# A change to a kernel

A Trainium2 kernel in raw Bass. Each change is traced through the code before it is run; then its result is given, and at the end why.

## The inputs

From the reference program:

~~~python
kernel_name = 'mk_adj_preln_d2_adj_r2_2b9f6e'
~~~

The reference program's inputs, by name, type and shape:

~~~text
x: float32 [3327, 256]
adj: float32 [3327, 3327]
L0_gnn_W_sa: float32 [256, 256]
L0_gnn_a_sa: float32 [1, 512]
L0_gnn_W_gcnb: float32 [256, 256]
L0_gnn_b_gcnb: float32 [256]
L0_gnn_Wa: float32 [1, 512]
L0_gnn_ba: float32 [1]
L0_gnn_Wb: float32 [1, 512]
L0_gnn_bb: float32 [1]
L1_gnn_W: float32 [256, 256]
L1_gnn_b: float32 [256]
~~~

## The kernel

This version passes the check below. Parts that the changes do not touch are left out, as marked.

~~~python
from contextlib import ExitStack
import concourse.bass as bass
from concourse import mybir
F32 = mybir.dt.float32
F16 = mybir.dt.float16
BF16 = mybir.dt.bfloat16
U32 = mybir.dt.uint32
ALU = mybir.AluOpType
ACT = mybir.ActivationFunctionType
P = 128
QUAD = 32
LN_EPS = 1e-5
SUM_EPS = 1e-5
SLOPE = 0.01
def gnn_kernel(nc, x, adj, W_sa, a_sa, W_g, b_g, Wa, ba, Wb, bb, W1, b1, out):
    N, D = x.shape
    PAIRS = -(-N // (2 * P))
    TILES = 2 * PAIRS
    QN = TILES * QUAD
    HALVES = D // P
    LAST = PAIRS - 1
    RING = 8
    LAG = 6
    ONE, G0, T0, HIW = D, D + 2, 2 * D + 2, 2 * D + 4
    LOW = 2 * D + 2
    GROUPS = [(0, 2), (2, 4), (4, 8), (8, PAIRS)]
    BATCHES = [(0, 1), (1, 2), (2, 3), (3, 4), (4, 5), (5, 7), (7, 9), (9, PAIRS)]
    CHUNKS = [(0, 6), (6, PAIRS)]
    SPREAD = [(1, 7), (7, PAIRS)]
    NC = len(CHUNKS)
    ORDER = [LAST - 1, LAST] + list(range(LAST - 1))
    def chunk_of(u):
        return [c for c, (a, b) in enumerate(CHUNKS) if a <= u < b][0]
    def batch_of(i):
        return [n for n, (a, b) in enumerate(BATCHES) if a <= i < b][0]
    def group_of(i):
        return [g for g, (a, b) in enumerate(GROUPS) if a <= i < b][0]
    with ExitStack() as ctx:
        def sb(name, shape, dt=F32):
            return ctx.enter_context(nc.sbuf_tensor(name, shape, dt))
        def ps(name, banks=1):
            return ctx.enter_context(nc.psum_tensor(name, [P, banks * 512], F32))
        def sem(name):
            return ctx.enter_context(nc.semaphore(name))
        sl_store = nc.dram_tensor("sl_store", [PAIRS, 2 * P], F32, kind="Internal").ap()
        adjT_store = nc.dram_tensor("adjT_store", [PAIRS, P, PAIRS * 256], U32, kind="Internal").ap()
        xs = sb("xs", [P, TILES, D])
        HI = sb("HI", [P, TILES, HIW], F16)
        LO = sb("LO", [P, TILES, LOW], F16)
# ... lines 50 to 52 left out
        adjT = [sb(f"adjT{k}", [P, PAIRS, 2, P, 2], BF16) for k in range(2)]
        Z = sb("Z", [P, RING, 2, 2 * P])
        E2 = sb("E2", [P, RING, 2, 2 * P], BF16)
        srw = sb("srw", [P, TILES, 6])
        sr99 = sb("sr99", [P, TILES])
        sr01 = sb("sr01", [P, TILES])
        el = sb("el", [P, TILES])
        bst = sb("bst", [P, 2, 2, 6])
        mv = sb("mv", [P, PAIRS, 2, 2])
        ve = sb("ve", [P, PAIRS, 2])
        rstd = sb("rstd", [P, PAIRS, 2])
        nmr = sb("nmr", [P, PAIRS, 2])
        unused = sb("unused", [P, 1])
        halfs = sb("halfs", [P, PAIRS, 2])
        epss = sb("epss", [P, PAIRS, 2])
        hf = sb("hf", [P, 2, 2, D])
        hTx = sb("hTx", [P, 2, 2, HALVES, 2 * P], F16)
        hfx = sb("hfx", [P, 2, HALVES, 2, P], F16)
        ident = sb("ident", [P, P])
        w6 = sb("w6", [P, 6, HALVES])
        w6rest = sb("w6rest", [P, 6, HALVES])
        w6s = sb("w6s", [P, HALVES, 18], BF16)
        bias2 = sb("bias2", [P, 2])
        nbias = sb("nbias", [P, 2])
        wrows = sb("wrows", [8, P])
# ... lines 78 to 85 left out
        wh = sb("wh", [P, HALVES, 2 * D], F16)
        wl = sb("wl", [P, HALVES, 2 * D], F16)
# ... lines 88 to 107 left out
        hTh, hTl = hTx[:, :, 0], hTx[:, :, 1]
# ... lines 109 to 124 left out
        dn = accA[1]
        def bank(t, e):
            return t[:, 512 * e:512 * e + 512]
        x_in = [sem(f"x_in{g}") for g in range(len(GROUPS))]
# ... lines 129 to 135 left out
        w1_in = sem("w1_in")
        bias_in = sem("bias_in")
        rep_in = sem("rep_in")
        pads = sem("pads")
        padrow = sem("padrow")
        consts = sem("consts")
        id0 = sem("id0")
        wprep = sem("wprep")
        nbias_ok = sem("nbias_ok")
        bnr = sem("bnr")
        stats = sem("stats")
        vplus = sem("vplus")
        rstd_ok = sem("rstd_ok")
        nmr_ok = sem("nmr_ok")
        bnr1 = sem("bnr1")
        stats1 = sem("stats1")
        vplus1 = sem("vplus1")
        rstd1_ok = sem("rstd1_ok")
        nmr1_ok = sem("nmr1_ok")
        hf_ok = sem("hf_ok")
        hT_ps = sem("hT_ps")
        hTh_ok = sem("hTh_ok")
        hTl_ok = sem("hTl_ok")
        proj = sem("proj")
        srw_ok = sem("srw_ok")
        sr99_ok = sem("sr99_ok")
        diag_ok = sem("diag_ok")
# ... lines 163 to 165 left out
        sl_in = [sem(f"sl_in{g}") for g in range(len(SPREAD))]
        el_ok = sem("el_ok")
        dn_ps = sem("dn_ps")
        hi_ok = sem("hi_ok")
        lo_ok = sem("lo_ok")
        th_ok = sem("th_ok")
        tc_ok = sem("tc_ok")
        wabs_ok = sem("wabs_ok")
# ... lines 174 to 177 left out
        whi_ok = sem("whi_ok")
        wlo_ok = sem("wlo_ok")
# ... lines 180 to 238 left out
        def x_count(g):
            return 16 * (4 if g < len(GROUPS) - 1 else 6)
        def adj_count(m, c):
            return 16 * (4 * (m + 1) if m < LAST else 4 * LAST + 12)
        def out_count(k, b):
            return 16 * sum({LAST: 3, LAST - 2: 2}.get(ORDER[j], 1) for j in range(k + 1) if j % 2 == b)
        block = ctx.enter_context(nc.Block())
        @block.sync
        def _(sp):
# ... lines 248 to 257 left out
            def spread_left(g):
                a, b = SPREAD[g]
                sp.wait_ge(srw_ok, b)
                sp.dma_start(bass.AP(sl_store.tensor, 2 * P * a, [[1, P], [P, 2 * (b - a)]]), srw[:, 2 * a:2 * b, 3],
                             allow_slow_non_contiguous=True).then_inc(sl_out[g], 16)
                sp.wait_ge(sl_out[g], 16)
                sp.dma_start(slw[:, a:b], bass.AP(sl_store.tensor, 2 * P * a, [[0, P], [2 * P, b - a], [1, 2 * P]])
                             ).then_inc(sl_in[g], 16)
            def keep_adj(m):
                sp.wait_ge(tr_ok, NC * (m + 1))
                sp.dma_start(adjT_store[m], adjT[m % 2][:].rearrange("p u e i v -> p (u e i v)").bitcast(U32)
                             ).then_inc(stored[m % 2], 16)
# ... lines 270 to 275 left out
            def turn_rows1(m):
                sp.wait_ge(hf1l_ok, m + 1)
                if m >= 1:
                    sp.wait_ge(dn1_ps, m)
                sp.dma_start_transpose(hTx[:, 0].rearrange("p a h (e i) -> p (a h e) i", e=2),
                                       hfx[:].rearrange("p a h e d -> p (a h e d)")).then_inc(hT1_in, 16)
# ... lines 282 to 300 left out
        def _(pool):
            pool.memset(ident[:], 0.0).then_inc(id0, 1)
            pool.memset(ones[:], 1.0).then_inc(consts, 1)
            pool.memset(halfs[:], -0.5).then_inc(consts, 1)
            pool.memset(epss[:], LN_EPS).then_inc(consts, 1)
            pool.memset(HI[:, :, ONE:G0], 1.0).then_inc(consts, 1)
            pool.wait_ge(id0, 1)
            pool.affine_select(out=ident[:], in_=ident[:], compare_op=ALU.not_equal, fill=1.0, base=0,
                               pattern=[[-1, P]], channel_multiplier=1).then_inc(consts, 1)
            def load_adj(m, c):
                u0, u1 = CHUNKS[c]
# ... lines 312 to 316 left out
                for b in range(4):
                    w0, w1_ = 64 * u0, min(64 * u1, QN if b < 3 else QN - 1)
                    base = m * 64 * N + QN * b + w0
                    if m < LAST:
                        src = bass.AP(adj.tensor, base, [[2 * N, QUAD], [N, 2], [QN * N, 4], [1, w1_ - w0]])
                        pool.dma_start(stage[32 * b:32 * b + 32, :, :, w0:w1_], src).then_inc(adj_in[c], 16)
                        continue
                    for e, r0, r1, rows in ((0, 0, 4, QUAD), (1, 0, 3, QUAD), (1, 3, 4, QUAD - 1)):
                        src = bass.AP(adj.tensor, base + (e + r0 * QN) * N,
                                      [[2 * N, rows], [QN * N, r1 - r0], [1, w1_ - w0]])
                        pool.dma_start(stage[32 * b:32 * b + rows, e, r0:r1, w0:w1_], src).then_inc(adj_in[c], 16)
            def inv_stds(n):
                a, b = BATCHES[n]
                pool.wait_ge(stats, b)
                pool.tensor_tensor(ve[:, a:b], mv[:, a:b, :, 1], epss[:, 0:b - a], ALU.add).then_inc(vplus, 1)
                pool.wait_ge(vplus, n + 1)
                pool.tensor_tensor(rstd[:, a:b], ve[:, a:b], halfs[:, 0:b - a], ALU.pow).then_inc(rstd_ok, 1)
            def score_parts(i):
                pool.wait_ge(srw_ok, i + 1)
                tiles = slice(2 * i, 2 * i + 2)
                pool.tensor_scalar(sr99[:, tiles], srw[:, tiles, 0], 1.0 - SLOPE, None, ALU.mult).then_inc(sr99_ok, 1)
                pool.tensor_scalar(sr01[:, tiles], srw[:, tiles, 0], -SLOPE, None, ALU.mult).then_inc(sr99_ok, 1)
            def gate_columns(i):
                pool.wait_ge(srw_ok, i + 1)
                pool.wait_ge(winv_ok, 2)
                tiles = slice(2 * i, 2 * i + 2)
                if i >= 1:
                    pool.wait_ge(tc_ok, i)
                pool.tensor_scalar(tcol[:], srw[:, tiles, 4:6], winv[:, 2:3], None, ALU.mult).then_inc(tcol_ok, 1)
                pool.wait_ge(tcol_ok, i + 1)
                pool.tensor_copy(HI[:, tiles, T0:HIW], tcol[:]).then_inc(th_ok, 1)
                pool.wait_ge(th_ok, i + 1)
                pool.tensor_tensor(LO[:, tiles, 2 * D:LOW], tcol[:], HI[:, tiles, T0:HIW],
                                   ALU.subtract).then_inc(tc_ok, 1)
            def score_weight_parts():
                pool.wait_ge(wprep, 2 * HALVES)
                pool.wait_ge(w6_ok, 2)
                part = [w6s[:, :, 6 * j:6 * j + 6].rearrange("p h k -> p k h") for j in range(3)]
                pool.tensor_copy(part[0], w6[:]).then_inc(w6s_ok, 1)
                pool.wait_ge(w6s_ok, 1)
                pool.tensor_tensor(w6rest[:], w6[:], part[0], ALU.subtract).then_inc(w6r_ok, 1)
                pool.wait_ge(w6r_ok, 1)
                pool.tensor_copy(part[1], w6rest[:]).then_inc(w6s_ok, 1)
                pool.wait_ge(w6s_ok, 2)
                pool.tensor_tensor(part[2], w6rest[:], part[1], ALU.subtract).then_inc(w6s_ok, 1)
            pool.wait_ge(consts, 5)
            inv_stds(0)
            inv_stds(1)
# ... lines 365 to 369 left out
            pool.wait_ge(bias_in, 32)
            pool.tensor_scalar(nbias[:], bias2[:], -1.0, None, ALU.mult).then_inc(nbias_ok, 1)
            loads = {6: (1, 0), 7: (1, 1), 11: (2, 0), 12: (2, 1)}
            for s in range(PAIRS):
# ... lines 374 to 381 left out
            def with_bias(m):
                pool.wait_ge(gate_ok, m + 1)
                if m == 0:
                    pool.wait_ge(rep_in, 32)
                else:
                    pool.wait_ge(wx_ok, m)
                for e in range(2):
                    ins = pool.tensor_scalar(wm[:, e], bgrep[:], gate[:, e, 1:2], None, ALU.mult)
                ins.then_inc(bgb_ok, 1)
                pool.wait_ge(bgb_ok, m + 1)
                pool.wait_ge(ub_ok, 2 * m + 2)
                pool.tensor_tensor(wm[:], wm[:], ub[:], ALU.add).then_inc(bg_ok, 1)
            def residual(m):
                pool.wait_ge(wx_ok, m + 1)
                pool.tensor_scalar(wx[:], wx[:], 0.5, 0.5, ALU.mult, ALU.add).then_inc(half_ok, 1)
                pool.wait_ge(half_ok, m + 1)
                tiles = slice(2 * m, 2 * m + 2)
                pool.tensor_tensor(xs[:, tiles], xs[:, tiles], wx[:], ALU.add).then_inc(x1_ok, 1)
            def inv_std1(m):
                pool.wait_ge(stats1, m + 1)
                pool.tensor_tensor(ve[:, m], mv[:, m, :, 1], epss[:, 0], ALU.add).then_inc(vplus1, 1)
                pool.wait_ge(vplus1, m + 1)
                pool.tensor_tensor(rstd[:, m], ve[:, m], halfs[:, 0], ALU.pow).then_inc(rstd1_ok, 1)
            load_adj(3, 0)
            with_bias(0)
# ... lines 407 to 436 left out
        def _(act):
# ... lines 438 to 441 left out
            act.dma_start(arep, bass.AP(a_sa.tensor, 0, [[0, P], [1, 2 * D]])).then_inc(arep_in, 16)
            act.wait_ge(consts, 5)
            act.activation(unused[:], halfs[:, 0, 0:1], ACT.Exp)
            def norm(i):
                act.wait_ge(x_in[group_of(i)], x_count(group_of(i)))
                act.wait_ge(nmr_ok, batch_of(i) + 1)
                if i >= 2:
                    act.wait_ge(hT_ps, i - 1)
                for e in range(2):
                    act.activation(hf[:, i % 2, e], xs[:, 2 * i + e], ACT.Relu, bias=nmr[:, i, e:e + 1],
                                   scale=rstd[:, i, e:e + 1]).then_inc(hf_ok, 1)
            def turned(i):
                act.wait_ge(hT_ps, i + 1)
                if 2 <= i <= 3:
                    act.wait_ge(proj, i - 1)
                if i >= 2:
                    act.wait_ge(dn_ps, 2 * i - 2)
                act.activation(hTh[:, i % 2].rearrange("p h n -> p (h n)"), tp[:], ACT.Copy).then_inc(hTh_ok, 1)
            def first_weights(k):
                act.wait_ge(winv_ok, 1 if k < 2 else 2)
                src = wsg[k] if k < 2 else w1
                dst = wh[:, :, k * D:(k + 1) * D] if k < 2 else w1h[:]
                act.activation(dst, src, ACT.Copy, scale=winv[:, (0, 1, 3)[k]:(0, 1, 3)[k] + 1]).then_inc(whi_ok, 1)
            def first_half(i, e):
                src = dn[:].rearrange("p (e k d) -> p e k d", e=2, k=2)
                act.wait_ge(dn_ps, 2 * i + e + 1)
                dst = bass.AP(HI[:].tensor, (2 * i + e) * HIW, [[TILES * HIW, P], [G0, 2], [1, D]])
                act.activation(dst, src[:, e], ACT.Copy).then_inc(hi_ok, 1)
            def left_first():
                act.wait_ge(wide, 1)
                act.activation(slw[:, 0], bank(accE, 1)[:, 0:2 * P], ACT.Copy).then_inc(left_ok, 1)
            def leaky(m, u):
                n = m * PAIRS + u
                if n == 0:
                    act.wait_ge(left_ok, 1)
                if u == 0 and m in [a for a, _ in SPREAD]:
                    act.wait_ge(sl_in[[a for a, _ in SPREAD].index(m)], 16)
                if m == 0:
                    act.wait_ge(sr99_ok, 2 * u + 2)
                if n >= RING:
                    act.wait_ge(unit_done, n - RING + 1)
                for v in range(2):
                    t = 2 * u + v
                    ins = act.activation(Z[:, n % RING, v], slw[:, m], ACT.Relu, bias=sr99[:, t:t + 1],
                                         scale=1.0 - SLOPE)
                ins.then_inc(pl_ok, 1)
            def expo(m, u):
                n = m * PAIRS + u
                act.wait_ge(pl_ok, n + 1)
                for v in range(2):
                    t = 2 * u + v
                    ins = act.activation(Z[:, n % RING, v], Z[:, n % RING, v], ACT.Exp, bias=sr01[:, t:t + 1],
                                         scale=-1.0)
                ins.then_inc(exp_ok, 1)
            def gate_exp(m):
                act.wait_ge(zg_ok, m + 1)
                if m == 0:
                    act.wait_ge(nbias_ok, 1)
                for k in range(2):
                    ins = act.activation(eg[:, :, k], zg[:, :, k], ACT.Exp, bias=nbias[:, k:k + 1], scale=-1.0)
                ins.then_inc(eg_ok, 1)
            def gated_b(m):
                act.wait_ge(gscale_ok, m + 1)
                if m >= 1:
                    act.wait_ge(bg_ok, m)
                act.activation(degs[:, 2 * m:2 * m + 2], accA[m % 2][:].rearrange("p (e n) -> p e n", e=2)[:, :, 0],
                               ACT.Copy)
                for e in range(2):
                    act.activation(ub[:, e], bank(accA[m % 2], e)[:, 2:D + 2], ACT.Copy,
                                   scale=gscale[:, e, 1:2]).then_inc(ub_ok, 1)
            def half_tanh(m):
                act.wait_ge(wm_ok, 2 * m + 2)
                if m >= 1:
                    act.wait_ge(x1_ok, m)
                act.activation(wx[:], wm[:], ACT.Tanh, scale=0.5).then_inc(wx_ok, 1)
            def norm1(m):
                act.wait_ge(x1_ok, m + 1)
                act.wait_ge(nmr1_ok, m + 1)
                act.wait_ge(hf1l_ok, m) if m else act.wait_ge(hT_ps, PAIRS)
                for e in range(2):
                    act.activation(hf[:, 0, e], xs[:, 2 * m + e], ACT.Relu, bias=nmr[:, m, e:e + 1],
                                   scale=rstd[:, m, e:e + 1]).then_inc(hf1_ok, 1)
            def rounded1(m):
                act.wait_ge(hf1_ok, 2 * m + 2)
                if m >= 1:
                    act.wait_ge(hT1_in, 16 * m)
                act.activation(hfx[:, 0].rearrange("p h e d -> p e h d"),
                               hf[:, 0].rearrange("p e (h d) -> p e h d", h=HALVES), ACT.Copy).then_inc(hf1h_ok, 1)
            def first_halves1(m):
                act.wait_ge(dn1_ps, m + 1)
                act.activation(HI1[:, 2 * m:2 * m + 2, :], pw[:].rearrange("p (e d) -> p e d", e=2),
                               ACT.Copy).then_inc(hi1_ok, 1)
# ... lines 534 to 538 left out
            for s in range(PAIRS + 7):
                if s == 0:
                    first_half(0, 0)
                if s + 1 < PAIRS:
                    turned(s + 1)
                if s == 0:
                    first_half(0, 1)
                if s + 2 < PAIRS:
                    norm(s + 2)
                if 0 <= s - 6 < PAIRS:
                    expo(0, s - 6)
                if 0 < s < PAIRS:
                    first_half(s, 0)
                    first_half(s, 1)
                if s == 2:
                    left_first()
                if 0 <= s - 5 < PAIRS:
                    leaky(0, s - 5)
                if s == 11:
                    first_weights(2)
            for m in range(1, PAIRS):
                for u in range(PAIRS + 1):
                    if u == 1 and m >= 2:
                        norm1(m - 2)
                    if u == 2 and m >= 2:
                        rounded1(m - 2)
                    if u == 6 and m >= 3:
                        first_halves1(m - 3)
                    if u == 7:
                        half_tanh(m - 1)
                    if m == 1 and u == 1:
                        act.wait_ge(srw_ok, PAIRS)
                        act.activation(el[:], srw[:, :, 3], ACT.Exp, scale=SLOPE).then_inc(el_ok, 1)
                    if m == 1 and u == 3:
                        gate_exp(0)
                    if m == 1 and u == 5:
                        gated_b(0)
                    if u == (10 if m == 1 else 9):
                        gate_exp(m)
                    if u == 12:
                        gated_b(m)
                    if u < PAIRS:
                        leaky(m, u)
                    if u >= 1:
                        expo(m, u - 1)
            norm1(LAST - 1)
            rounded1(LAST - 1)
            first_halves1(LAST - 2)
            half_tanh(LAST)
            first_halves1(LAST - 1)
# ... lines 589 to 615 left out
        def _(pe):
            def transposes(dst, src):
                for h in range(HALVES):
                    for e in range(2):
                        ins = pe.transpose(dst[:, (2 * h + e) * P:(2 * h + e + 1) * P],
                                           src[:, e, h * P:(h + 1) * P], ident[:])
                return ins
            def turn(i):
                pe.wait_ge(hf_ok, 2 * i + 2)
                if i >= 1:
                    pe.wait_ge(hTl_ok, i)
                transposes(tp, hf[:, i % 2]).then_inc(hT_ps, 1)
            def keep_busy(n):
                for _ in range(n):
                    pe.matmul(accA[0][:, 0:2 * P], ones[:].bitcast(BF16)[:, 0:P], ones[:].bitcast(BF16), start=True,
                              stop=True)
            def turn_weights():
                pe.wait_ge(wrows_in, 32)
                pe.transpose(pw[:, 0:8], wrows[:], ident[0:8, 0:8]).then_inc(wturn, 1)
            def project(i):
                if i == 0:
                    pe.wait_ge(w6s_ok, 3)
                pe.wait_ge(hTl_ok, i + 1)
                if i >= 1:
                    pe.wait_ge(srw_ok, i)
                for e in range(2):
                    for h in range(HALVES):
                        rows = slice(e * P, (e + 1) * P)
                        pe.matmul(pw[:, 18 * e:18 * e + 18], hTh[:, i % 2, h, rows], w6s[:, h], start=(h == 0),
                                  stop=False)
                        ins = pe.matmul(pw[:, 18 * e:18 * e + 12], hTl[:, i % 2, h, rows], w6s[:, h, 0:12],
                                        start=False, stop=(h == HALVES - 1))
                ins.then_inc(proj, 1)
            def widen_first():
                pe.wait_ge(diag_ok, 1)
                pe.matmul(bank(accE, 1)[:, 0:2 * P], ones[:], diag[:].rearrange("p e n -> p (e n)"), start=True,
                          stop=True).then_inc(wide, 1)
            def dense(i):
                if i == 0:
                    pe.wait_ge(wlo_ok, 2)
                pe.wait_ge(hTl_ok, i + 1)
                for e in range(2):
                    if i <= 1 and e == 1:
                        turn(i + 1)
                    if i == 1 and e == 1:
                        project(0)
                    if i >= 1:
                        pe.wait_ge(lo_ok, 2 * i - 1 + e)
                    rows = slice(e * P, (e + 1) * P)
                    for h in range(HALVES):
                        pe.matmul(bank(dn, e), hTh[:, i % 2, h, rows], wh[:, h], start=(h == 0), stop=False)
                        pe.matmul(bank(dn, e), hTh[:, i % 2, h, rows], wl[:, h], start=False, stop=False)
                        ins = pe.matmul(bank(dn, e), hTl[:, i % 2, h, rows], wh[:, h], start=False,
                                        stop=(h == HALVES - 1))
                    ins.then_inc(dn_ps, 1)
            def spread_weights(k0, k1, n):
                pe.wait_ge(wdiag_ok, n)
                pe.matmul(accE[:, 0:(k1 - k0) * P], ones16, wdiag[:, k0:k1].rearrange("p k n -> p (k n)"),
                          start=True, stop=True).then_inc(wspread, 1)
            def neighbours(m, u):
                if u in [a for a, _ in CHUNKS]:
                    pe.wait_ge(tr_ok, NC * m + chunk_of(u) + 1)
                if u == 0 and m >= 2:
                    pe.wait_ge(ub_ok, 2 * (m - 1))
                if u == 0 and m == 1:
                    pe.wait_ge(lo_ok, 2 * PAIRS)
                if m == 0:
                    pe.wait_ge(lo_ok, 2 * u + 2)
                    pe.wait_ge(tc_ok, u + 1)
                for v in range(2):
                    t = 2 * u + v
                    for e in range(2):
                        w = adjT[m % 2][:, u, e, :, v]
                        dst = bank(accA[m % 2], e)
                        pe.matmul(dst[:, 0:D + 4], w, HI[:, t, ONE:HIW], start=(t == 0), stop=False)
                        ins = pe.matmul(dst[:, 2:D + 4], w, LO[:, t, D:LOW], start=False, stop=(t == TILES - 1))
                if u == LAST:
                    ins.then_inc(a_done, 1)
            def unit(m, u):
# ... lines 695 to 701 left out
                if m == 0:
                    pe.wait_ge(lo_ok, 2 * u + 2)
                for v in range(2):
                    t = 2 * u + v
# ... lines 706 to 715 left out
            def dense1(m):
                if m == 0:
                    pe.wait_ge(wlo_ok, 3)
                    pe.wait_ge(srw_ok, PAIRS)
                else:
                    pe.wait_ge(lo1_ok, m)
# ... lines 722 to 730 left out
            SETS = [accA[1], accA[0], accE]
# ... lines 732 to 755 left out
            def pooled_tile(k, e):
                if e == 0:
                    pe.wait_ge(y_ok, 2 * (k - 2))
                for u in range(PAIRS):
                    if e == 0 and u in [a for a, _ in CHUNKS]:
                        pe.wait_ge(adj_ld[chunk_of(u)][k % 3], 16 * ((k - 2) // 3 + 1))
                    for v in range(2):
                        t = 2 * u + v
                        w = adj1[k % 3][:, u, e, :, v]
                        dst = bank(SETS[k % 3], e)[:, 0:D]
                        pe.matmul(dst, w, HI1[:, t, :], start=(t == 0), stop=False)
                        ins = pe.matmul(dst, w, LO1[:, t, :], start=False, stop=(t == TILES - 1))
                ins.then_inc(tile_done, 1)
            pe.wait_ge(consts, 5)
            keep_busy(16)
            turn_weights()
            keep_busy(8)
            spread_weights(0, 2, 1)
            turn(0)
            keep_busy(20)
            for s in range(PAIRS):
                dense(s)
                if s == 0:
                    keep_busy(5)
                if s == 1:
                    spread_weights(2, 4, 2)
                    turn(3)
                    project(1)
                if s == 2:
                    project(2)
                    widen_first()
                if 2 <= s and s + 2 < PAIRS:
                    turn(s + 2)
                if 1 <= s < 4:
                    keep_busy(4)
                if s >= 6:
                    neighbours(0, s - 6)
                if s >= 7:
                    unit(0, s - 7)
                if s >= 2 and s + 1 < PAIRS:
                    project(s + 1)
            for u in range(PAIRS - 6, PAIRS):
                neighbours(0, u)
# ... lines 799 to 841 left out
        def _(dve):
            dve.memset(stage[96:P, :, :, QN - 1:QN], 0.0).then_inc(pads, 1)
            dve.memset(xs[96:P, TILES - 1, :], 0.0).then_inc(pads, 1)
            def row_stats(i):
                dve.wait_ge(x_in[group_of(i)], x_count(group_of(i)))
                if i >= 2:
                    dve.wait_ge(stats, i - 1)
                for e in range(2):
                    ins = dve.bn_stats(bst[:, i % 2, e], xs[:, 2 * i + e])
                ins.then_inc(bnr, 1)
                dve.wait_ge(bnr, i + 1)
                for e in range(2):
                    ins = dve.bn_aggr(mv[:, i, e], bst[:, i % 2, e])
                ins.then_inc(stats, 1)
            def minus_mean(n):
                a, b = BATCHES[n]
                dve.wait_ge(rstd_ok, n + 1)
                dve.scalar_tensor_tensor(out=nmr[:, a:b], in0=mv[:, a:b, :, 0], scalar=-1.0, in1=rstd[:, a:b],
                                         op0=ALU.mult, op1=ALU.mult).then_inc(nmr_ok, 1)
            def score_weights():
                dve.wait_ge(wsg_in, 32)
                dve.wait_ge(arep_in, 16)
                for h in range(HALVES):
                    for k, dst in enumerate((w6[:, 3, h:h + 1], w6[:, 0, h:h + 1])):
                        dve.tensor_tensor_reduce(out=prod[2 * h + k], in0=wsg[0][:, h, :],
                                                 in1=arep[:, k * D:(k + 1) * D], scale=1.0, scalar=0.0, op0=ALU.mult,
                                                 op1=ALU.add, accum_out=dst).then_inc(wprep, 1)
            def largest(k0, k1):
                for k in range(k0, k1):
                    src = [wsg[0].rearrange("p h d -> p (h d)"), wsg[1].rearrange("p h d -> p (h d)"),
                           w6[:, 4:6, :].rearrange("p k h -> p (k h)"), w1.rearrange("p h d -> p (h d)")][k]
                    dve.tensor_reduce(out=wabs[:, k:k + 1], in_=src, axis=mybir.AxisListType.X, op=ALU.max,
                                      apply_absolute_value=True).then_inc(wabs_ok, 1)
            def on_diagonal(k0, k1):
                dve.wait_ge(wabs_ok, k1)
                for k in range(k0, k1):
                    ins = dve.tensor_scalar(wdiag[:, k], ident[:], wabs[:, k:k + 1], None, ALU.mult)
                ins.then_inc(wdiag_ok, 1)
            def scales(k0, k1, done):
                dve.wait_ge(wspread, done)
                dve.tensor_reduce(out=wmax0[:, k0:k1],
                                  in_=accE[:, 0:(k1 - k0) * P].rearrange("p (k n) -> p k n", k=k1 - k0),
                                  axis=mybir.AxisListType.X, op=ALU.max).then_inc(wmax_c, 1)
                dve.wait_ge(wmax_c, 2 * done - 1)
                dve.tensor_scalar(wmax[:, k0:k1], wmax0[:, k0:k1], 1e-30, None, ALU.max).then_inc(wmax_c, 1)
                dve.wait_ge(wmax_c, 2 * done)
                dve.reciprocal(winv[:, k0:k1], wmax[:, k0:k1]).then_inc(winv_ok, 1)
            def second_weights(k):
                dve.wait_ge(whi_ok, k + 1)
                dve.wait_ge(winv_ok, 1 if k < 2 else 2)
                src = wsg[k] if k < 2 else w1
                hi = wh[:, :, k * D:(k + 1) * D] if k < 2 else w1h[:]
                lo = wl[:, :, k * D:(k + 1) * D] if k < 2 else w1l[:]
                col = (0, 1, 3)[k]
                dve.scalar_tensor_tensor(out=lo, in0=src, scalar=winv[:, col:col + 1], in1=hi, op0=ALU.mult,
                                         op1=ALU.subtract).then_inc(wlo_ok, 1)
            def turned_second(i):
                dve.wait_ge(hTh_ok, i + 1)
                dve.tensor_tensor(hTl[:, i % 2].rearrange("p h n -> p (h n)"), tp[:],
                                  hTh[:, i % 2].rearrange("p h n -> p (h n)"), ALU.subtract).then_inc(hTl_ok, 1)
            def take_scores(i):
                dve.wait_ge(proj, i + 1)
                dve.tensor_reduce(out=srw[:, 2 * i:2 * i + 2, :],
                                  in_=pw[:, 0:36].rearrange("p (e j k) -> p e k j", e=2, j=3),
                                  axis=mybir.AxisListType.X, op=ALU.add).then_inc(srw_ok, 1)
            def diagonal_first():
                dve.wait_ge(srw_ok, 1)
                for e in range(2):
                    ins = dve.tensor_scalar(diag[:, e], ident[:], srw[:, e, 3:4], None, ALU.mult)
                ins.then_inc(diag_ok, 1)
            def second_half(i, e):
                dve.wait_ge(hi_ok, 2 * i + e + 1)
                first = bass.AP(HI[:].tensor, (2 * i + e) * HIW, [[TILES * HIW, P], [G0, 2], [1, D]])
                dve.tensor_tensor(LO[:, 2 * i + e, 0:2 * D].rearrange("p (k d) -> p k d", k=2),
                                  bank(dn, e).rearrange("p (k d) -> p k d", k=2), first,
                                  ALU.subtract).then_inc(lo_ok, 1)
            def turn_adj(m, c):
                u0, u1 = CHUNKS[c]
                dve.wait_ge(adj_in[c], adj_count(m, c))
                if m >= 2:
                    if m == 2:
                        dve.wait_ge(unit_done, u1)
                    else:
                        dve.wait_ge(a_done, m - 1)
                    dve.wait_ge(mask_ok, (m - 2) * PAIRS + u1)
                    dve.wait_ge(stored[m % 2], 16 * (m // 2))
                for e in range(2):
                    src = stage[:, e].bitcast(U32).rearrange("p b (u r) -> p b u r", r=QUAD)[:, :, u0:u1]
                    dst = adjT[m % 2][:, u0:u1, e].rearrange("p u (b c) v -> p b u (c v)", b=4).bitcast(U32)
                    ins = dve.transpose(dst, src)
                ins.then_inc(tr_ok, 1)
            def mask(m, u):
                n = m * PAIRS + u
                dve.wait_ge(exp_ok, n + 1)
                dve.wait_ge(tr_ok, NC * m + chunk_of(u) + 1)
                rows = adjT[m % 2][:, u].rearrange("p e i v -> p v (e i)")
                dve.tensor_tensor(Z[:, n % RING], rows, Z[:, n % RING], ALU.mult).then_inc(mask_ok, 1)
            def split(m, u):
                n = m * PAIRS + u
                dve.wait_ge(mask_ok, n + 1)
                hi = Z[:, n % RING].bitcast(BF16).rearrange("p v (i w) -> p v i w", w=2)[:, :, :, 1]
                dve.tensor_tensor(E2[:, n % RING], Z[:, n % RING], hi, ALU.subtract).then_inc(e2_ok, 1)
            def gate_args(m):
                dve.wait_ge(a_done, m + 1)
                for e in range(2):
                    ins = dve.scalar_tensor_tensor(out=zg[:, e], in0=bank(accA[m % 2], e)[:, D + 2:D + 4],
                                                   scalar=wmax[:, 2:3], in1=srw[:, 2 * m + e, 1:3], op0=ALU.mult,
                                                   op1=ALU.add)
                ins.then_inc(zg_ok, 1)
            def gates(m):
                dve.wait_ge(eg_ok, m + 1)
                dve.tensor_scalar(eg1[:], eg[:], 1.0, None, ALU.add).then_inc(gate_c, 1)
                dve.wait_ge(gate_c, m + 1)
                if m >= 1:
                    dve.wait_ge(ub_ok, 2 * m)
                    dve.wait_ge(bg_ok, m)
                dve.reciprocal(gate[:], eg1[:]).then_inc(gate_ok, 1)
                dve.wait_ge(gate_ok, m + 1)
                dve.tensor_tensor(gscale[:], gate[:], bass.AP(wmax[:].tensor, 0, [[4, P], [0, 2], [1, 2]]),
                                  ALU.mult).then_inc(gscale_ok, 1)
            def row_sums(m):
                if m == 0:
                    dve.wait_ge(el_ok, 1)
                dve.wait_ge(unit_done, (m + 1) * PAIRS)
                for e in range(2):
                    ins = dve.scalar_tensor_tensor(out=ssum[:, e:e + 1], in0=el[:, 2 * m + e:2 * m + e + 1],
                                                   scalar=SUM_EPS, in1=bank(accE, e)[:, D:D + 1], op0=ALU.mult,
                                                   op1=ALU.add)
                ins.then_inc(rs_c, 1)
                dve.wait_ge(rs_c, m + 1)
                dve.reciprocal(rs[:], ssum[:]).then_inc(rs_ok, 1)
                dve.wait_ge(rs_ok, m + 1)
                dve.tensor_tensor(rsg[:], rs[:], gscale[:, :, 0], ALU.mult).then_inc(rsg_ok, 1)
                dve.wait_ge(rsg_ok, m + 1)
                dve.wait_ge(bg_ok, m + 1)
                for e in range(2):
                    dve.scalar_tensor_tensor(out=wm[:, e], in0=bank(accE, e)[:, 0:D], scalar=rsg[:, e:e + 1],
                                             in1=wm[:, e], op0=ALU.mult, op1=ALU.add).then_inc(wm_ok, 1)
            def row_stats1(m):
                dve.wait_ge(x1_ok, m + 1)
                for e in range(2):
                    ins = dve.bn_stats(bst[:, 0, e], xs[:, 2 * m + e])
                ins.then_inc(bnr1, 1)
                dve.wait_ge(bnr1, m + 1)
                for e in range(2):
                    ins = dve.bn_aggr(mv[:, m, e], bst[:, 0, e])
                ins.then_inc(stats1, 1)
            def minus_mean1(m):
                dve.wait_ge(rstd1_ok, m + 1)
                dve.scalar_tensor_tensor(out=nmr[:, m], in0=mv[:, m, :, 0], scalar=-1.0, in1=rstd[:, m],
                                         op0=ALU.mult, op1=ALU.mult).then_inc(nmr1_ok, 1)
            def rounded_second1(m):
                dve.wait_ge(hf1h_ok, m + 1)
                dve.tensor_tensor(hfx[:, 1].rearrange("p h e d -> p e h d"),
                                  hf[:, 0].rearrange("p e (h d) -> p e h d", h=HALVES),
                                  hfx[:, 0].rearrange("p h e d -> p e h d"), ALU.subtract).then_inc(hf1l_ok, 1)
            def second_halves1(m):
                dve.wait_ge(hi1_ok, m + 1)
                dve.tensor_tensor(LO1[:, 2 * m:2 * m + 2, :], pw[:].rearrange("p (e d) -> p e d", e=2),
                                  HI1[:, 2 * m:2 * m + 2, :], ALU.subtract).then_inc(lo1_ok, 1)
            def gate_weights():
                dve.wait_ge(wturn, 1)
                rows = pw[:, 0:8].rearrange("p (k r) -> p k r", k=2)
                dve.tensor_copy(w6[:, 4:6, :], rows[:, :, 0:2]).then_inc(w6_ok, 1)
                dve.tensor_copy(w6[:, 1:3, :], rows[:, :, 2:4]).then_inc(w6_ok, 1)
                dve.wait_ge(w6_ok, 2)
            row_stats(0)
            row_stats(1)
            dve.wait_ge(wsg_in, 32)
            largest(0, 1)
            minus_mean(0)
            largest(1, 2)
            on_diagonal(0, 2)
            minus_mean(1)
            gate_weights()
            largest(2, 3)
            scales(0, 2, 1)
            second_weights(0)
            turned_second(0)
            second_weights(1)
            score_weights()
            row_stats(2)
            second_half(0, 0)
            minus_mean(2)
            turned_second(1)
            second_half(0, 1)
            dve.wait_ge(w1_in, 16)
            largest(3, 4)
            on_diagonal(2, 4)
            row_stats(3)
            take_scores(0)
            row_stats(4)
            minus_mean(3)
            scales(2, 4, 2)
            diagonal_first()
            turns = {5: (0, 0), 6: (0, 1), 10: (1, 0), 11: (1, 1)}
            for s in range(1, PAIRS + 6):
                if 2 < s < PAIRS:
                    take_scores(s)
                if s + 1 < PAIRS:
                    turned_second(s + 1)
                if s == 2:
                    minus_mean(5)
                if s < PAIRS:
                    second_half(s, 0)
                    second_half(s, 1)
                if s <= 2:
                    take_scores(s)
                if s in (1, 3, 5):
                    minus_mean({1: 4, 3: 6, 5: 7}[s])
                for j in (2 * s + 3, 2 * s + 4):
                    if j < PAIRS:
                        row_stats(j)
                if s == 12:
                    second_weights(2)
                if s in turns:
                    turn_adj(*turns[s])
                if 0 <= s - 6 < PAIRS:
                    mask(0, s - 6)
                    split(0, s - 6)
            for m in range(1, PAIRS):
                for u in range(PAIRS):
                    if m == 1 and u == 1:
                        gate_args(0)
                    if m == 1 and u == 2:
                        turn_adj(2, 0)
                    if m == 1 and u == 3:
                        gates(0)
                    if u == (6 if m == 1 else 4):
                        row_sums(m - 1)
                    if m == 1 and u == 7:
                        turn_adj(2, 1)
                    if u == 5 and m >= 2:
                        rounded_second1(m - 2)
                    if u == (8 if m == 1 else 6):
                        gate_args(m)
                    if u == 7 and m >= 3:
                        second_halves1(m - 3)
                    if u == 8 and m + 2 < PAIRS:
                        turn_adj(m + 2, 0)
                    if u == (11 if m == 1 else 9):
                        gates(m)
                    if u == 10:
                        row_stats1(m - 1)
                    if u == 12:
                        minus_mean1(m - 1)
                    mask(m, u)
                    split(m, u)
                if m + 2 < PAIRS:
                    turn_adj(m + 2, 1)
            row_sums(LAST)
            rounded_second1(LAST - 1)
            second_halves1(LAST - 2)
# ... lines 1095 to 1099 left out
            def degrees():
                dve.wait_ge(ub_ok, 2 * PAIRS)
                dve.tensor_scalar(degm[:], degs[:], 1.0, None, ALU.max).then_inc(degm_ok, 1)
                dve.wait_ge(degm_ok, 1)
                dve.reciprocal(drp[:], degm[:]).then_inc(drp_ok, 1)
                dve.wait_ge(drp_ok, 1)
                dve.tensor_scalar(drw[:], drp[:], wmax[:, 3:4], None, ALU.mult).then_inc(drw_ok, 1)
                dve.tensor_scalar(selfw[:], drp[:], 1.0, wmax[:, 3:4], ALU.add, ALU.mult).then_inc(selfw_ok, 1)
                dve.wait_ge(drw_ok, 1)
            def pooled_out(k, e):
                t = 2 * ORDER[k] + e
                dve.scalar_tensor_tensor(out=[wx, wm][k % 2][:, e], in0=bank([accA[1], accA[0], accE][k % 3], e)[:, 0:D],
                                         scalar=drw[:, t:t + 1], in1=hpw[:, e], op0=ALU.mult,
                                         op1=ALU.add).then_inc(y_ok, 1)
# ... lines 1114 to 1126 left out
            def output_tile(k, e):
                dve.wait_ge(tile_done, e + 1)
                dve.wait_ge(hpw_ok, k + 1)
                dve.wait_ge(o_ok, k - 1)
                pooled_out(k, e)
                dve.wait_ge(y_ok, 2 * k + 1 + e)
                dve.wait_ge(o_out[k % 2], out_count(k - 2, k % 2))
                dve.scalar_tensor_tensor(out=osb[k % 2][:, e], in0=[wx, wm][k % 2][:, e], scalar=0.0,
                                         in1=xs[:, 2 * ORDER[k] + e],
                                         op0=ALU.max, op1=ALU.add).then_inc(o_ok, 1)
# ... lines 1137 to 1141 left out
_INS = ['x', 'adj', 'L0_gnn_W_sa', 'L0_gnn_a_sa', 'L0_gnn_W_gcnb', 'L0_gnn_b_gcnb', 'L0_gnn_Wa', 'L0_gnn_ba',
        'L0_gnn_Wb', 'L0_gnn_bb', 'L1_gnn_W', 'L1_gnn_b']
def kernel(**inputs):
# ... lines 1145 to 1150 left out
    for name in _INS:
        a = _np.ascontiguousarray(inputs[name])
        arrays[f"in_{name}_dram"] = a
        args.append(nc.dram_tensor(f"in_{name}_dram", a.shape, _mybir.dt.from_np(a.dtype), kind="ExternalInput").ap())
    shape = inputs['x'].shape
    args.append(nc.dram_tensor("out_0_dram", shape, _mybir.dt.float32, kind="ExternalOutput").ap())
# ... lines 1157 to 1160 left out
~~~

## The check

Each version is built for the chip and then run in the instruction-level simulator with its race detector on. The run must end, and the outputs must be finite and agree with the reference within bounds. A version can fail by a data race, a semaphore race, a deadlock, NaN or inf, wrong values, a read of memory that it has not written, or a refusal by the build. The simulator fills memory that was never written with NaN and refuses most reads of bytes that still belong to an earlier tile.

## Change 1, to the kernel above

~~~diff
--- before.py
+++ after.py
@@ -62,6 +62,7 @@
         ve = sb("ve", [P, PAIRS, 2])
         rstd = sb("rstd", [P, PAIRS, 2])
         nmr = sb("nmr", [P, PAIRS, 2])
+        nmean = sb("nmean", [P, PAIRS, 2])
         unused = sb("unused", [P, 1])
         halfs = sb("halfs", [P, PAIRS, 2])
         epss = sb("epss", [P, PAIRS, 2])
@@ -145,6 +146,7 @@
         bnr = sem("bnr")
         stats = sem("stats")
         vplus = sem("vplus")
+        nmean_ok = sem("nmean_ok")
         rstd_ok = sem("rstd_ok")
         nmr_ok = sem("nmr_ok")
         bnr1 = sem("bnr1")
@@ -329,8 +331,12 @@
                 a, b = BATCHES[n]
                 pool.wait_ge(stats, b)
                 pool.tensor_tensor(ve[:, a:b], mv[:, a:b, :, 1], epss[:, 0:b - a], ALU.add).then_inc(vplus, 1)
+                pool.tensor_scalar(nmean[:, a:b], mv[:, a:b, :, 0], -1.0, None, ALU.mult).then_inc(nmean_ok, 1)
                 pool.wait_ge(vplus, n + 1)
                 pool.tensor_tensor(rstd[:, a:b], ve[:, a:b], halfs[:, 0:b - a], ALU.pow).then_inc(rstd_ok, 1)
+                pool.wait_ge(nmean_ok, n + 1)
+                pool.wait_ge(rstd_ok, n + 1)
+                pool.tensor_tensor(nmr[:, a:b], nmean[:, a:b], rstd[:, a:b], ALU.mult).then_inc(nmr_ok, 1)
             def score_parts(i):
                 pool.wait_ge(srw_ok, i + 1)
                 tiles = slice(2 * i, 2 * i + 2)
@@ -550,12 +556,16 @@
                 if 0 < s < PAIRS:
                     first_half(s, 0)
                     first_half(s, 1)
-                if s == 2:
+                if s == 3:
                     left_first()
                 if 0 <= s - 5 < PAIRS:
                     leaky(0, s - 5)
                 if s == 11:
                     first_weights(2)
+            act.wait_ge(srw_ok, PAIRS)
+            act.activation(el[:], srw[:, :, 3], ACT.Exp, scale=SLOPE).then_inc(el_ok, 1)
+            gate_exp(0)
+            gated_b(0)
             for m in range(1, PAIRS):
                 for u in range(PAIRS + 1):
                     if u == 1 and m >= 2:
@@ -566,14 +576,7 @@
                         first_halves1(m - 3)
                     if u == 7:
                         half_tanh(m - 1)
-                    if m == 1 and u == 1:
-                        act.wait_ge(srw_ok, PAIRS)
-                        act.activation(el[:], srw[:, :, 3], ACT.Exp, scale=SLOPE).then_inc(el_ok, 1)
-                    if m == 1 and u == 3:
-                        gate_exp(0)
-                    if m == 1 and u == 5:
-                        gated_b(0)
-                    if u == (10 if m == 1 else 9):
+                    if u == 9:
                         gate_exp(m)
                     if u == 12:
                         gated_b(m)
@@ -651,21 +654,37 @@
                 pe.matmul(bank(accE, 1)[:, 0:2 * P], ones[:], diag[:].rearrange("p e n -> p (e n)"), start=True,
                           stop=True).then_inc(wide, 1)
             def dense(i):
-                if i == 0:
-                    pe.wait_ge(wlo_ok, 2)
                 pe.wait_ge(hTl_ok, i + 1)
                 for e in range(2):
-                    if i <= 1 and e == 1:
-                        turn(i + 1)
                     if i == 1 and e == 1:
+                        turn(2)
                         project(0)
-                    if i >= 1:
-                        pe.wait_ge(lo_ok, 2 * i - 1 + e)
+                    pe.wait_ge(lo_ok, 2 * i - 1 + e)
                     rows = slice(e * P, (e + 1) * P)
                     for h in range(HALVES):
                         pe.matmul(bank(dn, e), hTh[:, i % 2, h, rows], wh[:, h], start=(h == 0), stop=False)
                         pe.matmul(bank(dn, e), hTh[:, i % 2, h, rows], wl[:, h], start=False, stop=False)
                         ins = pe.matmul(bank(dn, e), hTl[:, i % 2, h, rows], wh[:, h], start=False,
+                                        stop=(h == HALVES - 1))
+                    ins.then_inc(dn_ps, 1)
+            def dense_first():
+                rows = [slice(e * P, (e + 1) * P) for e in range(2)]
+                pe.wait_ge(hTh_ok, 1)
+                for k in range(2):
+                    pe.wait_ge(whi_ok, k + 1)
+                    for e in range(2):
+                        for h in range(HALVES):
+                            pe.matmul(bank(dn, e)[:, k * D:(k + 1) * D], hTh[:, 0, h, rows[e]],
+                                      wh[:, h, k * D:(k + 1) * D], start=(k == 0 and h == 0), stop=False)
+                pe.wait_ge(hTl_ok, 1)
+                for e in range(2):
+                    for h in range(HALVES):
+                        pe.matmul(bank(dn, e), hTl[:, 0, h, rows[e]], wh[:, h], start=False, stop=False)
+                turn(1)
+                pe.wait_ge(wlo_ok, 2)
+                for e in range(2):
+                    for h in range(HALVES):
+                        ins = pe.matmul(bank(dn, e), hTh[:, 0, h, rows[e]], wl[:, h], start=False,
                                         stop=(h == HALVES - 1))
                     ins.then_inc(dn_ps, 1)
             def spread_weights(k0, k1, n):
@@ -774,15 +793,16 @@
             turn(0)
             keep_busy(20)
             for s in range(PAIRS):
-                dense(s)
+                dense(s) if s else dense_first()
                 if s == 0:
                     keep_busy(5)
                 if s == 1:
-                    spread_weights(2, 4, 2)
                     turn(3)
                     project(1)
                 if s == 2:
+                    spread_weights(2, 4, 2)
                     project(2)
+                if s == 3:
                     widen_first()
                 if 2 <= s and s + 2 < PAIRS:
                     turn(s + 2)
@@ -853,11 +873,6 @@
                 for e in range(2):
                     ins = dve.bn_aggr(mv[:, i, e], bst[:, i % 2, e])
                 ins.then_inc(stats, 1)
-            def minus_mean(n):
-                a, b = BATCHES[n]
-                dve.wait_ge(rstd_ok, n + 1)
-                dve.scalar_tensor_tensor(out=nmr[:, a:b], in0=mv[:, a:b, :, 0], scalar=-1.0, in1=rstd[:, a:b],
-                                         op0=ALU.mult, op1=ALU.mult).then_inc(nmr_ok, 1)
             def score_weights():
                 dve.wait_ge(wsg_in, 32)
                 dve.wait_ge(arep_in, 16)
@@ -1009,10 +1024,8 @@
             row_stats(1)
             dve.wait_ge(wsg_in, 32)
             largest(0, 1)
-            minus_mean(0)
             largest(1, 2)
             on_diagonal(0, 2)
-            minus_mean(1)
             gate_weights()
             largest(2, 3)
             scales(0, 2, 1)
@@ -1022,34 +1035,33 @@
             score_weights()
             row_stats(2)
             second_half(0, 0)
-            minus_mean(2)
             turned_second(1)
             second_half(0, 1)
+            row_stats(3)
+            take_scores(0)
+            turned_second(2)
+            second_half(1, 0)
+            second_half(1, 1)
             dve.wait_ge(w1_in, 16)
             largest(3, 4)
             on_diagonal(2, 4)
-            row_stats(3)
-            take_scores(0)
+            take_scores(1)
             row_stats(4)
-            minus_mean(3)
-            scales(2, 4, 2)
-            diagonal_first()
+            row_stats(5)
             turns = {5: (0, 0), 6: (0, 1), 10: (1, 0), 11: (1, 1)}
-            for s in range(1, PAIRS + 6):
+            for s in range(2, PAIRS + 6):
                 if 2 < s < PAIRS:
                     take_scores(s)
                 if s + 1 < PAIRS:
                     turned_second(s + 1)
-                if s == 2:
-                    minus_mean(5)
                 if s < PAIRS:
                     second_half(s, 0)
                     second_half(s, 1)
-                if s <= 2:
-                    take_scores(s)
-                if s in (1, 3, 5):
-                    minus_mean({1: 4, 3: 6, 5: 7}[s])
-                for j in (2 * s + 3, 2 * s + 4):
+                if s == 2:
+                    take_scores(2)
+                    scales(2, 4, 2)
+                    diagonal_first()
+                for j in (2 * s + 2, 2 * s + 3):
                     if j < PAIRS:
                         row_stats(j)
                 if s == 12:
@@ -1059,27 +1071,24 @@
                 if 0 <= s - 6 < PAIRS:
                     mask(0, s - 6)
                     split(0, s - 6)
+            gate_args(0)
+            gates(0)
+            turn_adj(2, 0)
             for m in range(1, PAIRS):
                 for u in range(PAIRS):
-                    if m == 1 and u == 1:
-                        gate_args(0)
-                    if m == 1 and u == 2:
-                        turn_adj(2, 0)
-                    if m == 1 and u == 3:
-                        gates(0)
-                    if u == (6 if m == 1 else 4):
+                    if u == 4:
                         row_sums(m - 1)
-                    if m == 1 and u == 7:
+                    if m == 1 and u == 6:
                         turn_adj(2, 1)
                     if u == 5 and m >= 2:
                         rounded_second1(m - 2)
-                    if u == (8 if m == 1 else 6):
+                    if u == 6:
                         gate_args(m)
                     if u == 7 and m >= 3:
                         second_halves1(m - 3)
                     if u == 8 and m + 2 < PAIRS:
                         turn_adj(m + 2, 0)
-                    if u == (11 if m == 1 else 9):
+                    if u == 9:
                         gates(m)
                     if u == 10:
                         row_stats1(m - 1)
~~~

### Trace

**Step 1. The hunks in order.**
- New SBUF `nmean` [P, PAIRS, 2] and new semaphore `nmean_ok`.
- `inv_stds`: Pool now also writes `nmean` and `nmr`, and increments `nmr_ok`.
- ACT: `left_first` moves from s=2 to s=3. `el`, `gate_exp(0)` and `gated_b(0)` go ahead of the m=1 loop. `gate_exp(1)` goes to u=9.
- PE: `dense` loses its i=0 case. `dense_first` splits the products by column half in `dn` (accA[1]). `spread_weights(2, 4, 2)` goes to s=2 and `widen_first` to s=3.
- DVE: `minus_mean` goes. The prologue takes in most of s=1. `scales(2, 4, 2)` and `diagonal_first` go to s=2. The row statistics indices shift.
- DVE: `gate_args(0)`, `gates(0)` and `turn_adj(2, 0)` precede m=1. `row_sums(0)` goes to u=4, `turn_adj(2, 1)` and `gate_args(1)` to u=6, `gates(1)` to u=9.

**Step 2. Pool's `nmr`.** Does each read see a finished write? `nmean` is read after `pool.wait_ge(nmean_ok, n + 1)`, and `rstd` after `pool.wait_ge(rstd_ok, n + 1)`. All operands are SBUF fp32, legal for GpSimd. `mv` is covered by `pool.wait_ge(stats, b)`. The product is still -mean times rstd. Each batch has its own `nmean` columns, so nothing is overwritten. `norm` waits for `nmr_ok` at `batch_of(i) + 1`, which has one increment per batch, all from Pool.

**Step 3. Later rewrites.** `row_stats1(m)` rewrites `mv[:, m]`, and `minus_mean1(m)` rewrites `nmr[:, m]`. The first waits for `x1_ok`, which lies behind the projections and therefore behind `norm(m)` and its `nmr_ok` wait. That wait covers Pool's reads of `mv` and `rstd` as well. The removed DVE wait on `rstd_ok` ordered only the removed instruction's own reads.

**Step 4. `dense_first` and the written bits.** Each e has its own bank. `start=(k == 0 and h == 0)` is true once per bank. The Trainium skill's PSUM page says that such a start clears the bits of the whole bank in the written quadrants. The k=0 columns are then set. The first k=1 matmul has start False, finds clear bits on its columns and overwrites; h=1 adds. The k=1 half does not disturb the k=0 sums. The two later groups add over all 512 columns, giving the same three products as before.

**Step 5. `dense_first` and its inputs.** `wh` half k is covered by `whi_ok` k+1, `hTl` by `hTl_ok` 1, and `wl` by `wlo_ok` 2. `turn(1)` overwrites `tp` after `hTl_ok` 1, when both readers have finished. It now runs before `dn_ps` 1, so could ACT be stuck in `first_half(0, 0)` with `norm(1)` still ahead? ACT's loop starts at `norm(2)`, so `norm(1)` belongs to its prologue, before that call. The same holds for `first_weights(0)` and `first_weights(1)`. No cycle arises.

**Step 6. Start-up.** DVE's `row_stats(2)` gives `stats` 3, then `nmr_ok` 3 and `norm(2)`. PE `dense(1)` at e=1 runs `turn(2)` and `project(0)`, so `take_scores(0)` proceeds. `turned(2)` waits for `proj` 1 and `dn_ps` 2, the latter after every read of `hTh[0]` by `dense_first`. `second_half(1, 0)` needs ACT's `norm(3)`, hence `stats` 4; `row_stats(3)` stands before it. `turn(3)` and `project(1)` give `hT_ps` 4 and `proj` 2. `take_scores(1)` gives `srw_ok` 2, which `project(2)` needs.

**Step 7. Can the later `scales(2, 4, 2)` block Pool?** `gate_columns(0)` waits for `winv_ok` 2. DVE gives it at s=2 after `second_half(2, 1)`. That needs ACT's `first_half(2, 1)`, which stands behind `norm(4)`, which needs `nmr_ok` 5 from `inv_stds(4)`. Pool must therefore issue `inv_stds(4)` before `gate_columns(0)`. The Pool lines holding both calls are left out. The old DVE order proves this for batch 3, since `minus_mean(3)` preceded `scales`, but not for batch 4. `stats` 5 itself is ready from the DVE prologue. This stays open as a risk and is not an established cycle.

**Step 8. Remaining batches.** Batch 5 needs `stats` 7, and s=2 runs `row_stats(6)` and `row_stats(7)` before ACT's `norm(5)` at s=3 is needed. Batch 6 needs `stats` 9: s=3 runs rows 8 and 9, and `norm(7)` comes at s=5. The last batch starts at row 9, whose `norm` is at s=7. With PAIRS = 13, which the u=12 calls suggest, s=5 supplies row 12. No row is missed: the prologue has 0 to 5, and the loop starts at 6.

**Step 9. accE.** The two-diagonal spread fills 256 columns of bank 0, while `widen_first` fills bank 1. `scales(2, 4, 2)` waits for `wspread` 2. `widen_first` at s=3 waits for `diag_ok`, given at DVE s=2, and ACT takes it at s=3 after `wide` 1. `leaky(0, 0)` comes later, at s=5. `widen_first` also precedes the first `unit`, issued at s=7.

**Step 10. hTh reuse.** `turned(3)` has `proj` 2. `turned(4)` has no `proj` wait, but `hT_ps` 5 comes from `turn(4)`, issued after `project(2)`. The Trainium skill's TensorE page says matmuls complete in program order, which protects that read.

**Step 11. The m=0 gates.** `gate_args(0)` waits for `a_done` 1. ACT has already issued all of `expo(0, *)`, so DVE finishes its masks. ACT's `gate_exp(0)` answers `zg_ok` 1, `gates(0)` answers `eg_ok` 1, and `gated_b(0)` takes `gscale_ok` 1. None waits for an m=1 unit. Besides its `adj_in[0]` load, `turn_adj(2, 0)` needs `unit_done` 6, `mask_ok` 6 and `stored[0]` 16, these three from m=0 work; `neighbours(0, *)` has finished by `a_done` 1.

**Step 12. The m=1 loop.** `row_sums(0)` at u=4 waits for `bg_ok` 1. Pool's `with_bias(0)` needs `gate_ok` 1 and `ub_ok` 2, both released before u=0; the preceding `load_adj(3, 0)` can reuse its chunk after `turn_adj(2, 0)`. ACT's `half_tanh(0)` at u=7 follows `expo(1, 3)`, so DVE reaches u=4. `gate_exp(1)` at ACT u=9 follows `expo(1, 7)`, enough for DVE u=6. `gates(1)` at DVE u=9 needs `eg_ok` 2, issued before `expo(1, 8)` in the same ACT turn. `zg` and `eg` were consumed for m=0 before reuse.

**Step 13. `gate_args(1)` at u=6.** It needs `a_done` 2 after only masks (1, 0) to (1, 5). The PE interleave for m=1 is in omitted lines. Later m already used u=6, which supports but does not prove that enough neighbour work is ahead. `neighbours(1, *)` itself needs only `tr_ok` up to 4 and `lo_ok` 2·PAIRS, both available.

**Step 14. Weighing.** No printed line yields a race, a missing operand or a wrong product. The remaining danger is a deadlock through hidden queue order, chiefly Pool's `inv_stds(4)` against `gate_columns(0)`. The riskiest new access is Pool's read of `rstd` for `nmr`, closed by `pool.wait_ge(rstd_ok, n + 1)`. The forecast is a pass, with a hang as the main alternative.

Verdict before the run: it passes the check (chance of passing: 77 in 100).

### Result

The version failed with a data race.

~~~text
RaceCondition: Single-core race (core 0)
READ(ident) without proper synchronization with prior op WRITE(ident) which is Pool instruction #11, but this READ is only synchronized with Pool instructions through #4.
Prior Instruction I-198 :  PL TensorScalarAffineSelect out=[dt.float32@ident_set:[[128, 128], [1, 128]]] in=[R[Pool_val_1065353216_199], dt.float32@ident_set:[[128, 128], [1, 128]]] base=0 pattern=[[-1, 128]] channel_multiplier=1 compare_op=AluOpType.not_equal fill_value=nan  update:S[consts]++1
Current Instruction I-8116 : DVE TensorScalarPtr wait:S[wabs_ok]>=2 out=[dt.bfloat16@ub_set:[[1024, 128], [1, 128]]] in=[dt.float32@ident_set:[[128, 128], [1, 128]], dt.float32@wabs_set:[[4, 128], [1, 1]]] op0=AluOpType.mult reverse0=False op1=AluOpType.bypass reverse1=False apply_transpose=False is_tensor_scalar_addr=False is_scalar_tensor_tensor=False is_tensor_tensor_scan=False negate_second_output=False 
~~~

## Trying a fix

The message says that a DVE `TensorScalarPtr` waiting for `wabs_ok` 2 reads `ident` while Pool's `affine_select`, Pool #11, is unordered with it; DVE is synchronized with Pool only through #4. The read is `on_diagonal(0, 2)`. Its wait covers `wabs`, which DVE wrote itself. Before the change `minus_mean(0)` stood ahead of it and waited for `rstd_ok` 1, which Pool gives only after `pool.wait_ge(consts, 5)`, so it covered `ident` too. The change removed that call. The repair must order the read after all five `consts` increments: `ones`, `halfs`, `epss`, the `HI` column and the `affine_select`. One DVE wait just before `on_diagonal(0, 2)` supplies this without putting the Pool work back on DVE. It also covers the later reads in `on_diagonal(2, 4)` and `diagonal_first`.

~~~diff
--- before.py
+++ after.py
@@ -1026,4 +1026,5 @@
             largest(0, 1)
             largest(1, 2)
+            dve.wait_ge(consts, 5)
             on_diagonal(0, 2)
             gate_weights()
~~~

`consts` reaches 5 only when the `affine_select` has completed, so every later DVE read of `ident` is ordered. Pool gives these five increments before it needs anything from DVE, and nothing increments `consts` further, so the wait adds no cycle and no uncounted increment. The remaining risk is a fault hidden so far: a deadlock over `inv_stds(4)` and `gate_columns(0)` in the left-out Pool lines, or a race on shared memory. That keeps the chance moderate. Chance of passing: 82 in 100.

The patched version passed the check.

The pass confirms the missing order on `ident`, in the simulator; the patched version was not run on a chip. The patch cures the fault and gives up no part of the change: DVE only waits before its first diagonal until Pool has finished its constants. The same wait further up the DVE prologue, before `largest(1, 2)`, would do too. The forecast's "nothing increments `consts` further" rests partly on left-out lines.

## Why change 1 failed

A wait orders all later instructions of its engine behind the work it covers, not just the instruction that it was written for. By the Trainium skill's architecture overview, engines synchronize only through semaphores. The order of `ident` for DVE was such a side effect of the batch 0 wait in `minus_mean`. The waits on input loads and on DVE's own results that stayed ahead of the diagonal did not supply it.

On a chip the engines are ordered only by semaphores, as the Trainium skill's architecture overview states. Nothing would stop DVE from reading a zeroed or half-built `ident`, giving wrong weight maxima and scales. The hazard is real; whether the `x` and weight loads usually arrive late enough to hide it was not run.

The trace in hindsight. Step 3 went wrong. It says "The removed DVE wait on `rstd_ok` ordered only the removed instruction's own reads." That was asserted from the operands of `minus_mean` alone, without listing the later DVE instructions that read Pool's data. Step 9 followed accE and the `diag_ok` order but never asked who orders `ident` for the first diagonal.

Step 14's "No printed line yields a race" is false, since the unordered read is in a printed line. Step 14 sent the remaining risk to a Pool deadlock; the patched version, which keeps that order, passed, so the deadlock did not occur in the simulator.

To carry over. When a change removes a cross-engine wait together with its instruction, list every later read or write on that engine that relied on work the wait covered, directly or through other engines, constants included. Then find an order that still covers each one, or add a wait.
